# A change to a kernel

A Trainium2 kernel in raw Bass. Each change is traced through the code before it is run; then its result is given, and at the end why.

## The inputs

From the reference program:

~~~python
kernel_name = 'mk_xattn_ffn_d4_seqx_r8_74d624'
~~~

The reference program's inputs, by name, type and shape:

~~~text
x: float32 [64, 128, 128]
ctx_1024: float32 [64, 120, 128]
mask_BxS2_bf0: bool [64, 120]
mask_1x1xSxS2_ik0: int32 [1, 1, 128, 120]
L0_xattn_Wq: float32 [128, 128]
L0_xattn_bq: float32 [128]
L0_xattn_Wk: float32 [128, 128]
L0_xattn_bk: float32 [128]
L0_xattn_Wv: float32 [128, 128]
L0_xattn_bv: float32 [128]
L0_xattn_Wo: float32 [128, 128]
L0_xattn_bo: float32 [128]
L0_ffn_prototypes: float32 [32, 128]
L0_ffn_B: float32 [32, 16, 128]
L0_ffn_A: float32 [32, 128, 16]
L0_ffn_bias: float32 [32, 128]
L0_ffn_temp: float32 []
L1_xattn_wq: float32 [128, 128]
L1_xattn_bq: float32 [128]
L1_xattn_wk: float32 [128, 128]
L1_xattn_bk: float32 [128]
L1_xattn_wv: float32 [128, 128]
L1_xattn_bv: float32 [128]
L1_xattn_wo: float32 [128, 128]
L1_xattn_bo: float32 [128]
L1_ffn_shared_up: float32 [2, 64, 128]
L1_ffn_shared_down: float32 [2, 128, 64]
L1_ffn_routed_up: float32 [16, 64, 128]
L1_ffn_routed_down: float32 [16, 128, 64]
L1_ffn_router_w: float32 [16, 128]
L2_xattn_W_q: float32 [128, 128]
L2_xattn_b_q: float32 [128]
L2_xattn_W_k: float32 [128, 128]
L2_xattn_b_k: float32 [128]
L2_xattn_W_v: float32 [128, 128]
L2_xattn_b_v: float32 [128]
L2_xattn_W_o: float32 [128, 128]
L2_xattn_b_o: float32 [128]
L2_ffn_wg: float32 [128, 8]
L2_ffn_w1: float32 [8, 128, 512]
L2_ffn_b1: float32 [8, 512]
L2_ffn_w2: float32 [8, 512, 128]
L2_ffn_b2: float32 [8, 128]
L3_xattn_Wq: float32 [128, 128]
L3_xattn_Wk: float32 [128, 128]
L3_xattn_Wv: float32 [128, 128]
L3_xattn_Wo: float32 [128, 128]
L3_ffn_ln1_scale: float32 [128]
L3_ffn_ln1_shift: float32 [128]
L3_ffn_wq: float32 [128, 128]
L3_ffn_wk: float32 [128, 128]
L3_ffn_wv: float32 [128, 128]
L3_ffn_wo: float32 [128, 128]
L3_ffn_bo: float32 [128]
L3_ffn_ln2_scale: float32 [128]
L3_ffn_ln2_shift: float32 [128]
L3_ffn_gate_w: float32 [128, 8]
L3_ffn_w1: float32 [8, 128, 256]
L3_ffn_w2: float32 [8, 128, 256]
L3_ffn_w3: float32 [8, 256, 128]
~~~

## The kernel

This version passes the check below. Parts that the changes do not touch are left out, as marked.

~~~python
from contextlib import ExitStack
import concourse.bass as bass
import numpy as np
from concourse import mybir
F32 = mybir.dt.float32
BF16 = mybir.dt.bfloat16
F32R = mybir.dt.float32r
U8 = mybir.dt.uint8
I32 = mybir.dt.int32
ALU = mybir.AluOpType
ACT = mybir.ActivationFunctionType
AX = mybir.AxisListType
P = 128
D = 128
NB = 64
GB = 4
NG = NB // GB
GT = GB * P
NH = 16
HD = D // NH
KC = 120
STRIDE = 4
KCLS = KC // STRIDE
# ... lines 24 to 51 left out
    def sb(name, shape, dt=F32):
        return stack.enter_context(nc.sbuf_tensor(name, shape, dt))
    def ps(name, shape, dt=F32):
        return stack.enter_context(nc.psum_tensor(name, shape, dt))
    def sem(name):
        handle = stack.enter_context(nc.semaphore(name))
        numbers.append(handle.num)
        return handle
# ... lines 60 to 123 left out
        sb, ps, sem = allocator(nc, stack)
# ... lines 125 to 146 left out
        sb, ps, sem = allocator(nc, stack)
# ... lines 148 to 165 left out
                    for b in range(i * NB // PARTS, (i + 1) * NB // PARTS):
                        nc.scalar.activation(R.x[:, b, :], R.x[:, b, :], ACT.Identity, scale=norm.rstd[:, b:b + 1],
                                             bias=shift[:, b:b + 1]).then_inc(y_ready, 1)
            @block.vector
            def _(dve):
                norm.vector(dve)
                nc.vector.scalar_tensor_tensor(shift[:], norm.mean[:], -1.0, norm.rstd[:], ALU.mult,
                                               ALU.mult).then_inc(shift_ready, 1)
                for b in range(NB):
                    dve.wait_ge(y_ready, b + 1)
                    nc.vector.bn_stats(R.stats[:, b, :], R.x[:, b, :]).then_inc(R.stats_done, 1)
def attention_phase(nc, R, I, name, wq, wk, wv, wo, bq=None, bk=None, bv=None, bo=None, hepos=False,
                    own_keys=False, mask=None, causal=None, pad=None, ln=None):
    packed = not hepos
    TR = 3 * 32
    LN_SLOTS = (0, 0, 0, 0) if own_keys else (1, 1, 2, 2)
    SUM_SLOT, STATS_SLOTS = 7, (10, 11, 14, 15)
    TURN, VALUES, RECIP, OUTPUT = (3, 4, 5, 7) if packed else (2, 3, 3, 4)
    KN = P if own_keys else KC
    U = 1 if hepos else 4
    S = GB * U
    W = 4 * KN
    steps_of = ["ht", "k", "q", "v"] if own_keys else ["k", "ht", "q", "v"]
    slot_of = dict(zip(steps_of, (0, 1, 2, 3) if U == 1 else (0, 4, 8 if mask is not None else 7, 13) if not own_keys else (1, 4, 8, 13)))
    with ExitStack() as stack:
        sb, ps, sem = allocator(nc, stack)
        n_ = lambda s: f"{name}_{s}"
        norm = Norm(nc, R, sb, sem, name)
        Wq, Wk, Wv, Wo = (sb(n_(s), [P, D]) for s in ("wq", "wk", "wv", "wo"))
        cols = sb(n_("cols"), [P, 6])
        bvb = sb(n_("bv"), [P, GB * D]) if bv is not None else None
        if bo is not None:
            bor = sb(n_("bo"), [1, D])
            bo_terms = sb(n_("bo_terms"), [1, 3, D], BF16)
            bo3 = sb(n_("bo3"), [P, D], BF16)
        H = sb(n_("h"), [P, GB, D])
        HT = [sb(n_(f"ht{i}"), [P, GT]) for i in range(2)]
        QT = [sb(n_(f"qt{i}"), [P, GT]) for i in range(1 if packed else 2)]
        KT = [sb(n_(f"kt{i}"), [P, GB, KN]) for i in range(1 if packed else 2)]
# ... lines 205 to 215 stand in the diff
        PR = [sb(n_(f"p{i}"), [P, W]) for i in range(4)]
        PT = [sb(n_(f"pt{i}"), [P, 4 * P]) for i in range(4)]
        MX = [sb(n_(f"mx{i}"), [P, 16 if hepos else 4]) for i in range(2)]
        RD = sb(n_("rd"), [P, P])
        CT = [sb(n_(f"ct{i}"), [P, P]) for i in range(2)]
        SC = [ps(n_(f"sc{i}"), [P, 512]) for i in range(2)]
        TP = [ps(n_(f"tp{i}"), [P, 512]) for i in range(2)]
        PJ = ps(n_("pj"), [P, 512])
        ND = [ps(n_(f"nd{i}"), [P, 4, P]) for i in range(2)]
        OUT = ps(n_("out"), [P, GB, D])
        if pad is not None:
            padu = sb(n_("padu"), [1, NB * KC], U8)
            padb = sb(n_("padb"), [1, NB, KC], BF16)
        if mask is not None:
            mski = sb(n_("mski"), [P, KC], I32)
            keep = sb(n_("keep"), [P, KC])
            some = sb(n_("some"), [P, 1])
            diag = sb(n_("diag"), [P, P], BF16)
            qfac = sb(n_("qfac"), [P, P])
        if mask is not None or causal is not None:
            addm = sb(n_("addm"), [P, KN], BF16)
        v_biased = sem(n_("v_biased"))
        weights_in = sem(n_("weights_in"))
        bo_split, bo3_zero, bo3_in = (sem(n_(s)) for s in ("bo_split", "bo3_zero", "bo3_in"))
# ... lines 240 to 245 stand in the diff
        psum_done = {s: sem(n_(f"{s}_psum")) for s in steps_of}
        ready = {s: sem(n_(f"{s}_ready")) for s in steps_of}
        km_ready = [sem(n_(f"km_ready{i}")) for i in range(4)]
        if packed:
            high_ready = {s: sem(n_(f"{s}_high_ready")) for s in "kq"}
            low_ready = {s: sem(n_(f"{s}_low_ready")) for s in "kq"}
            k3_in = [sem(n_(f"k3_in{i}")) for i in range(4)]
            q3_in = [sem(n_(f"q3_in{i}")) for i in range(4)]
        sc_ready, mx_ready, sub_ready, exp_ready = (sem(n_(s)) for s in ("sc_ready", "mx_ready", "sub_ready", "exp_ready"))
        tp_ready, pt_ready, pv_done = (sem(n_(s)) for s in ("tp_ready", "pt_ready", "pv_done"))
        rd_ready, ct_ready, o_done, x_added = (sem(n_(s)) for s in ("rd_ready", "ct_ready", "o_done", "x_added"))
        n_first = 2 + (bk is not None)
        n_weights = 3 + sum(a is not None for a in (bq, bo, mask, causal, pad)) + (GB if bv is not None else 0)
        n_weights += 2 * (ln is not None) + hepos
        n_prep = (bq is not None) + (pad is not None) + (5 if mask is not None else 0)
        def class_keys(pool, g, par):
            pool.wait_ge(ready["k"], g + 1)
            at_least(pool, sc_ready, (g - 1) * S)
            for j in range(4):
                nc.gpsimd.tensor_tensor(
                    KM[par][:, :, 0, j * KC:(j + 1) * KC].rearrange("p b (c k) -> p b c k", k=KCLS),
                    KT[par][:].rearrange("p b (c k) -> p b c k", k=KCLS),
                    slots[:, j, :].unsqueeze(1).unsqueeze(3).to_broadcast([P, GB, STRIDE, KCLS]),
                    ALU.mult).then_inc(km_ready[j], 1)
        def masked_keys(eng, v, g, par, units):
            at_least(eng, sc_ready, (g - 1) * S)
# ... lines 272 to 279 stand in the diff
            return bass.AP(a.tensor, a.offset, [list(a.ap[0]), [128, GB * 4], [40, 4], [1, 8]])
        with nc.Block() as block:
            @block.sync
            def _(sp):
                def ctx_load(g, par):
                    at_least(sp, psum_done["v"], g - 1)
                    sp.dma_start(CTX[par][:], I["ctxT"][:, bass.ds(g * GB, GB), :]).then_inc(ctx_in[par], 16)
# ... lines 287 to 293 stand in the diff
                    sp.dma_start(t[:], w).then_inc(weights_in, 16)
                for c, v in ((0, bq),) + (((3, ln[0]), (4, ln[1])) if ln else ()):
                    if v is not None:
                        sp.dma_start(cols[:, c:c + 1], v.rearrange("(p a) -> p a", a=1)).then_inc(weights_in, 16)
                if bv is not None:
                    for j in range(GB):
                        sp.dma_start(bvb[:, j * D:(j + 1) * D],
                                     v_broadcast(bv)).then_inc(weights_in, 16)
                if bo is not None:
                    sp.dma_start(bor[:], bo.rearrange("(a p) -> a p", a=1)).then_inc(weights_in, 16)
                if mask is not None:
                    sp.dma_start(mski[:], mask).then_inc(weights_in, 16)
                if causal is not None:
                    sp.dma_start(addm[:], causal).then_inc(weights_in, 16)
                if pad is not None:
                    sp.dma_start(padu[:], pad).then_inc(weights_in, 16)
                if hepos:
                    sp.dma_start(DM[0:KC, 0, :], I["classes"]).then_inc(weights_in, 16)
                def stack_first():
                    sp.wait_ge(low_ready["k"], 1)
                    for i in range(4):
                        for term, part in enumerate((HIGH, LOW, HIGH)):
                            sp.dma_start(K3[32 * term:32 * term + 32, i, :, :].rearrange("p b k -> p (b k)"),
                                         part["k"][32 * i:32 * i + 32, :].bitcast(F32)).then_inc(k3_in[i], 16)
                    sp.wait_ge(low_ready["q"], 1)
                    for i in (2, 3):
                        for term, part in enumerate((HIGH, HIGH, LOW)):
                            sp.dma_start(QR[0][32 * term:32 * term + 32, i, :].bitcast(F32),
                                         part["q"][32 * i:32 * i + 32, :].bitcast(F32)).then_inc(q3_in[i], 16)
                def stack_terms(g, par):
                    sp.wait_ge(low_ready["k"], g + 1)
                    for i in range(4):
                        at_least(sp, km_ready[i], g)
                        for term, part in enumerate((HIGH, LOW, HIGH)):
                            sp.dma_start(K3[32 * term:32 * term + 32, i, :, :].rearrange("p b k -> p (b k)"),
                                         part["k"][32 * i:32 * i + 32, :].bitcast(F32)).then_inc(k3_in[i], 16)
                    sp.wait_ge(low_ready["q"], g + 1)
                    for i in range(4):
                        at_least(sp, sc_ready, (g - 2) * S + (GB - 1) * U + i + 1)
                        for term, part in enumerate((HIGH, HIGH, LOW)):
                            sp.dma_start(QR[par][32 * term:32 * term + 32, i, :].bitcast(F32),
                                         part["q"][32 * i:32 * i + 32, :].bitcast(F32)).then_inc(q3_in[i], 16)
                if bo is not None:
                    sp.wait_ge(bo_split, 5)
                    sp.wait_ge(bo3_zero, 1)
                    for i in range(3):
                        sp.dma_start(bo3[i:i + 1, :], bo_terms[:, i, :]).then_inc(bo3_in, 16)
                if own_keys:
                    groups_loop(sp, lambda g, par, first, last: stack_first() if first else stack_terms(g, par), 3)
                    return
                ctx_load(1, 1)
                if hepos:
                    def pair(g):
                        ctx_load(g + 2, 0)
                        ctx_load(g + 3, 1)
                    pairs_loop(sp, NG - 2, pair)
                    return
                stack_first()
                def pair(g):
                    ctx_load(g + 2, 0)
                    stack_terms(g + 1, 1)
                    ctx_load(g + 3, 1)
                    stack_terms(g + 2, 0)
                pairs_loop(sp, NG - 2, pair)
                stack_terms(NG - 1, 1)
            @block.gpsimd
            def _(pool):
                if bo is not None:
                    nc.gpsimd.memset(bo3[:], 0.0).then_inc(bo3_zero, 1)
                for t in VM:
                    nc.gpsimd.memset(t[:], 0.0).then_inc(prep_pool, 1)
                if hepos:
                    pool.wait_ge(keys_first_in, 16 * n_first)
                    class_keys(pool, 0, 0)
                    groups_loop(pool, lambda g, par, first, last: None if last else class_keys(pool, g + 1, 1 - par))
                    return
                nc.gpsimd.memset(DM[:], 0.0).then_inc(prep_pool, 1)
                pool.wait_ge(prep_pool, 3)
                for i in range(4):
                    nc.gpsimd.memset(DM[:, i, 8 * i:8 * i + 8], 1.0).then_inc(prep_pool, 1)
                pool.wait_ge(keys_first_in, 16 * n_first)
                def low_part(step, g):
                    src = QT[0][:] if step == "q" else KT[0][:].rearrange("p b k -> p (b k)")
                    for i in range(4):
                        at_least(pool, (k3_in if step == "k" else q3_in)[i], 48 * g)
                    pool.wait_ge(high_ready[step], g + 1)
                    nc.gpsimd.tensor_tensor(LOW[step][:], src, HIGH[step][:].bitcast(F32),
                                            ALU.subtract).then_inc(low_ready[step], 1)
                def prepare(g, par):
                    low_part("k", g)
                    masked_keys(pool, nc.gpsimd, g, par, (0,))
                    low_part("q", g)
                    masked_keys(pool, nc.gpsimd, g, par, (1, 2, 3))
                def group(g, par, first, last):
# ... lines 388 to 393 stand in the diff
            def _(dve):
                v = nc.vector
                norm.vector(dve)
                dve.wait_ge(weights_in, 16 * n_weights)
                done = 0
                if bq is not None:
                    v.tensor_scalar(cols[:, 2:3], cols[:, 0:1], SCALE, None, ALU.mult).then_inc(prep, 1)
                    done += 1
                if pad is not None:
                    v.tensor_scalar(padb[0:1, :, :], padu[0:1, :].rearrange("p (b k) -> p b k", k=KC), FAR, None,
                                    ALU.mult).then_inc(prep, 1)
                    done += 1
                if mask is not None:
                    v.tensor_scalar(keep[:], mski[:], 0.0, None, ALU.not_equal).then_inc(prep, 1)
                    v.tensor_scalar(addm[:], mski[:], 0.0, -1.0e9, ALU.is_equal, ALU.mult).then_inc(prep, 1)
                    done += 2
                    dve.wait_ge(prep, done)
                    v.tensor_reduce(some[:], keep[:], AX.X, ALU.max).then_inc(prep, 1)
                    dve.wait_ge(prep, done + 1)
                    v.tensor_scalar(diag[:], R.ident[:], some[:, 0:1], None, ALU.mult).then_inc(prep, 1)
                    dve.wait_ge(f_psum, 1)
                    v.tensor_scalar(qfac[:], OUT[:, 0, :], SCALE, None, ALU.mult).then_inc(prep, 1)
                    done += 3
                    dve.wait_ge(prep, done)
                def ln_group(g):
                    at_least(dve, psum_done["ht"], g)
                    norm.apply(dve, g, H).then_inc(h_ready, 1)
                def ln_sequence(g, j):
                    at_least(dve, psum_done["ht"], g)
                    ins = norm.apply_one(dve, g, j, H)
                    if j == GB - 1:
                        ins.then_inc(h_ready, 1)
                def q_evict(g, par):
                    dve.wait_ge(psum_done["q"], g + 1)
                    at_least(dve, low_ready["q"], g)
                    o = QT[0][:].rearrange("p (b t) -> p b t", b=GB)
                    i = PJ[:].rearrange("p (b t) -> p b t", b=GB)
                    f = qfac[:].unsqueeze(1).to_broadcast([P, GB, P])
                    v.scalar_tensor_tensor(o, i, cols[:, 0:1], f, ALU.add, ALU.mult).then_inc(ready["q"], 1)
                def v_evict(g, par, first):
                    dve.wait_ge(psum_done["v"], g + 1)
                    if first:
                        dve.wait_ge(prep_pool, 2)
                    src = PJ[0:KN, :]
                    if hepos:
                        o = VM[par][0:KN, :, :].rearrange("p b (i c) -> p (b i) c", c=32)
                        cm = DM[0:KN, 0, :].unsqueeze(1).to_broadcast([KN, GB * 4, 32])
                        s = src.rearrange("p (b c) -> p b c", c=32)
                        v.tensor_tensor(s, s, bvb[0:KN, :].rearrange("p (b c) -> p b c", c=32),
# ... lines 443 to 445 left out
                    else:
                        v.tensor_tensor(diagonal(VM[par]), src.rearrange("p (b i d) -> p b i d", i=4, d=8),
                                        bvb[0:KN, :].rearrange("p (b i d) -> p b i d", i=4, d=8),
                                        ALU.add).then_inc(ready["v"], 1)
                def softmax_shift(g, s, between=()):
                    n = g * S + s
                    sc, mx = SC[s % 2], MX[s % 2]
                    k = KCLS if hepos else KN
                    heads = W // k
                    view = sc[:, 0:W].rearrange("p (h k) -> p h k", k=k)
# ... lines 456 to 461 left out
                    v.tensor_tensor(PR[s % 4][:].rearrange("p (h k) -> p h k", k=k), view,
                                    mx[:].unsqueeze(2).to_broadcast([P, heads, k]),
                                    ALU.subtract).then_inc(sub_ready, 1)
                def reciprocals(b, bt):
                    dve.wait_ge(pv_done, b * U + U)
# ... lines 467 to 483 left out
                def of_sequence(f, g, u):
                    f(g * GB + u // U, (u // U) % GB)
                def evicts(g, s, par):
                    if mask is not None and slot_of["q"] == s:
                        q_evict(g, par)
                    if bv is not None and slot_of["v"] == s:
                        v_evict(g, par, False)
                def work_at(g, s, par, first, last):
                    steps = []
                    u = s - RECIP
                    if (u + 1) % U == 0 and not (first and u < 0):
                        steps.append(lambda: of_sequence(reciprocals, g, u))
                        if U == 1:
                            steps.append(lambda: of_sequence(normalise, g, u))
                    if U > 1 and u % U == 0 and not (first and u <= 0):
                        steps.append(lambda: of_sequence(normalise, g, u - 1))
                    if not last:
                        if U > 1:
                            steps += [lambda j=j: ln_sequence(g + 1, j) for j in range(GB) if LN_SLOTS[j] == s]
                        steps.append(lambda: evicts(g + 1, s, 1 - par))
                    if not first:
                        if U == 1:
                            if s == 3:
                                steps.append(lambda: add_out(g - 1))
                        elif s == SUM_SLOT:
                            steps.append(lambda: add_sum(g - 1))
                        else:
                            steps += [lambda j=j: statistics(g - 1, j) for j in range(GB) if STATS_SLOTS[j] == s]
                    return steps
                def group(g, par, first, last):
                    for s in range(S):
                        work = work_at(g, s, par, first, last)
                        if U == 1 and s == 0 and not last:
                            ln_group(g + 1)
                        softmax_shift(g, s, () if U == 1 else work)
                        if U == 1:
                            for f in work:
                                f()
                    if last:
                        for u in range(S - RECIP, S):
                            if (u + 1) % U == 0:
                                of_sequence(reciprocals, g, u)
# ... lines 526 to 531 stand in the diff
                        if i < 2:
                            dve.wait_ge(bo_split, 2 * i + 1)
                            v.tensor_tensor(bor[:], bor[:], bo_terms[:, i, :], ALU.subtract).then_inc(bo_split, 1)
                            dve.wait_ge(bo_split, 2 * i + 2)
                if mask is not None:
                    q_evict(0, 0)
                if packed:
                    dve.wait_ge(high_ready["q"], 1)
                    v.tensor_tensor(LOW["q"][:], QT[0][:], HIGH["q"][:].bitcast(F32), ALU.subtract).then_inc(low_ready["q"], 1)
                if bv is not None:
# ... lines 542 to 548 stand in the diff
                a = nc.scalar
                norm.scalar(act)
                act.wait_ge(keys_first_in, 16 * n_first)
                def high_part(step, g):
                    src = QT[0][:] if step == "q" else KT[0][:].rearrange("p b k -> p (b k)")
                    act.wait_ge(ready[step], g + 1)
                    for i in range(4):
                        at_least(act, (k3_in if step == "k" else q3_in)[i], 48 * g)
                    a.activation(HIGH[step][:], src, ACT.Copy).then_inc(high_ready[step], 1)
                def evict(step, g, par):
                    if (step == "v" and bv is not None) or (step == "q" and mask is not None):
                        return
                    act.wait_ge(psum_done[step], g + 1)
                    pj = PJ
                    if step == "v":
                        at_least(act, pv_done, (g - 1) * S)
                        a.activation(diagonal(VM[par]), pj[0:KN, :].rearrange("p (b i d) -> p b i d", i=4, d=8),
                                     ACT.Copy).then_inc(ready[step], 1)
                        return
                    if step == "ht":
                        if ln:
                            ins = a.activation(HT[par][:], pj[:], ACT.Identity, scale=cols[:, 3:4], bias=cols[:, 4:5])
                        else:
                            ins = a.activation(HT[par][:], pj[:], ACT.Copy)
                    elif step == "q":
                        if packed:
                            at_least(act, low_ready["q"], g)
                        q_out = QT[0 if packed else par][:]
                        if bq is not None:
                            ins = a.activation(q_out, pj[:], ACT.Identity, scale=SCALE, bias=cols[:, 2:3])
                        else:
                            ins = a.activation(q_out, pj[:], ACT.Copy, scale=SCALE)
                    else:
                        if packed:
                            at_least(act, low_ready["k"], g)
                        else:
                            at_least(act, km_ready[3], g - 1)
                        k_in = pj[:, 0:W].rearrange("p (b k) -> p b k", k=KN)
                        k_out = KT[0 if packed else par][:]
                        if bk is not None:
# ... lines 589 to 596 left out
                def turned(g, s):
# ... lines 598 to 600 left out
                    a.activation(PT[s % 4][0:KN, :], TP[s % 2][0:KN, :], ACT.Copy).then_inc(pt_ready, 1)
                def group(g, par, first, last):
                    for s in range(S):
# ... lines 604 to 606 left out
                        if not last:
                            for step in steps_of:
                                if slot_of[step] == s:
                                    evict(step, g + 1, 1 - par)
                                    if packed and step in "kq":
# ... lines 612 to 615 left out
                for step in steps_of:
# ... lines 617 to 622 left out
                    if packed and step in "kq":
                        high_part(step, 0)
                    if packed and step == "v":
                        act.wait_ge(low_ready["q"], 1)
                        for i in (0, 1):
                            for term, part in enumerate((HIGH, HIGH, LOW)):
                                act.dma_start(QR[0][32 * term:32 * term + 32, i, :].bitcast(F32),
                                              part["q"][32 * i:32 * i + 32, :].bitcast(F32)).then_inc(q3_in[i], 16)
                groups_loop(act, group, 3 if U == 1 else 1)
            @block.tensor
            def _(pe):
                t = nc.tensor
                pe.wait_ge(keys_first_in, 16 * n_first)
                def project(step, g, par):
                    pj = PJ
                    n = steps_of.index(step)
                    at_least(pe, ready[steps_of[n - 1]], g + 1 if n else g)
                    if step == "ht":
                        pe.wait_ge(h_ready, g + 1)
                        for j in range(GB):
                            last = t.transpose(pj[:, j * P:(j + 1) * P], H[:, j, :], R.ident[:])
                    elif step == "q":
                        pe.wait_ge(ready["ht"], g + 1)
                        last = t.matmul(pj[:], Wq[:], HT[par][:], start=True, stop=True)
                    elif step == "k":
                        keys_there(g, par)
                        src = HT[par][:] if own_keys else CTX[par][:].rearrange("p b k -> p (b k)")
                        last = t.matmul(pj[:, 0:W], Wk[:], src, start=True, stop=True)
                    else:
                        keys_there(g, par)
                        for j in range(GB):
                            src = HT[par][:, j * P:(j + 1) * P] if own_keys else CTX[par][:, j, :]
                            last = t.matmul(pj[0:KN, j * D:(j + 1) * D], src, Wv[:], start=True, stop=True)
                    last.then_inc(psum_done[step], 1)
                def keys_there(g, par):
                    if own_keys:
                        pe.wait_ge(ready["ht"], g + 1)
                    else:
                        pe.wait_ge(ctx_in[par], ctx_count(g, par))
                def scores(g, s, par):
# ... lines 663 to 668 stand in the diff
                        for slot in range(4):
                            pe.wait_ge(km_ready[slot], g + 1)
                        pe.wait_ge(ready["q"], g + 1)
                    at_least(pe, sub_ready, n - 1)
                    masked = mask is not None or causal is not None or pad is not None
                    queries, keys = ((QR[par][:, i, j * P:(j + 1) * P], KM[par][:, i, j, :]) if packed else
                                     (QT[par][:, j * P:(j + 1) * P], KM[par][:, j, i, :]))
                    last = t.matmul(SC[s % 2][:, 0:W], queries, keys, start=True, stop=not masked)
                    if pad is not None:
                        b = g * GB + j
                        rows = padb[0:1, b, :].unsqueeze(1).to_broadcast([1, 4, KC])
                        last = t.matmul(SC[s % 2][:, 0:W], R.ones_bf[0:1, :], rows, start=False, stop=True)
                    elif masked:
                        last = t.matmul(SC[s % 2][:, 0:W], R.ident_bf[:],
                                        addm[:].unsqueeze(1).to_broadcast([P, 4, KN]), start=False, stop=True)
                    last.then_inc(sc_ready, 1)
                def turn(g, s):
                    n = g * S + s
                    pe.wait_ge(exp_ready, n + 1)
                    at_least(pe, pt_ready, n - 1)
                    for q in range(4):
                        last = t.transpose(TP[s % 2][0:KN, q * P:(q + 1) * P], PR[s % 4][:, q * KN:(q + 1) * KN],
                                           R.ident[:])
                    last.then_inc(tp_ready, 1)
                def values(g, s, par, whats=(0, 1)):
                    n = g * S + s
                    j, i = (s // U) % GB, s % U
                    if s % S == 0:
                        pe.wait_ge(ready["v"], g + s // S + 1)
                    pe.wait_ge(pt_ready, n + 1)
                    if i == 0:
                        at_least(pe, ct_ready, g * GB + s // U - 1)
                    for what in whats:
                        for q in range(4):
                            if what == 1:
                                w = DM[0:KN, i, :]
                            elif hepos:
                                w = VM[par][0:KN, j, 32 * q:32 * q + 32]
                            else:
                                h = 4 * q + i
                                w = VM[par][0:KN, j, 32 * h:32 * h + 32]
                            last = t.matmul(ND[j % 2][32 * q:32 * q + 32, what, :], w,
                                            PT[s % 4][0:KN, q * P:(q + 1) * P],
                                            start=(what == 0 and i == 0), stop=(i == U - 1), skip_group_check=True,
# ... lines 713 to 715 left out
                def output(g, b, bt):
                    pe.wait_ge(ct_ready, b + 1)
                    if bt == 0:
                        at_least(pe, x_added, g)
                        if bo is not None:
                            t.matmul(OUT[:], R.ones_bf[:], bo3[:].unsqueeze(1).to_broadcast([P, GB, D]), start=True,
                                     stop=False, skip_group_check=True)
                    t.matmul(OUT[:, bt, :], CT[bt % 2][:], Wo[:], start=bo is None, stop=True,
                             skip_group_check=True).then_inc(o_done, 1)
                def behind(g, s, par, first):
                    if not (first and s < TURN) and s - TURN < S:
                        turn(g, s - TURN)
                    if U == 1:
                        if not (first and s < VALUES) and s - VALUES < S:
                            values(g, s - VALUES, par if s >= VALUES else 1 - par)
                    elif s % 2 == 1 and not (first and s < VALUES) and s - VALUES < S:
                        two = (s - VALUES - 1, s - VALUES)
                        for what in range(2):
                            for u in two:
                                values(g, u, par if s >= VALUES else 1 - par, (what,))
                    u = s - OUTPUT
                    if not (first and u < 0) and (u + 1) % U == 0:
                        gg = g if u >= 0 else g - 1
                        output(gg, g * GB + u // U, (u // U) % GB)
                def group(g, par, first, last):
                    for s in range(S):
                        scores(g, s, par)
                        behind(g, s, par, first)
                        if not last:
                            for step in steps_of:
                                if slot_of[step] == s:
                                    project(step, g + 1, 1 - par)
                    if last:
                        for s in range(S, S + OUTPUT):
                            behind(g, s, par, False)
                project(steps_of[0], 0, 0)
                pe.wait_ge(weights_in, 16 * n_weights)
                at_least(pe, prep, n_prep - 1 if mask is not None else n_prep)
                if mask is not None:
                    t.matmul(OUT[:, 0, :], R.ones_bf[:], diag[:], start=True, stop=True).then_inc(f_psum, 1)
                for step in steps_of[1:]:
                    project(step, 0, 0)
# ... lines 758 to 763 stand in the diff
                    groups_loop(pe, group, 3 if U == 1 else 1)
def ctx_count(g, par):
    return (g + 2 - par) * 8
def v_broadcast(v):
    return v.rearrange("(a p) -> a p", a=1).to_broadcast([P, D])
class Experts:
    def __init__(self, nc, R, sb, sem, name, E, by_rows=False):
        self.E = E
        self.by_rows = by_rows
        if by_rows:
            self.rows = sb(name + "_rows", [P, NB, ROW])
            self.slots = sb(name + "_slots", [P, 2, NB])
            self.kept = sb(name + "_kept", [P, 2, NB])
            self.weight = sb(name + "_weight", [P, 2, NB])
        else:
            self.ht = sb(name + "_htall", [P, NB * P])
        self.logits = sb(name + "_logits", [P, NB, E])
        self.gates = sb(name + "_gates", [P, NB, E])
def top_choices(nc, v, link, X, cur, scratch, rank, E, k, chosen, each=None):
    m, eq, r = scratch
    bc = lambda a: a.unsqueeze(2).to_broadcast([P, NB, E])
    for it in range(k):
        link(v.tensor_reduce(m[:], cur, AX.X, ALU.max))
        link(v.tensor_tensor(eq[:], cur, bc(m[:]), ALU.is_equal))
        link(v.tensor_tensor(eq[:], eq[:], rank[:].unsqueeze(1).to_broadcast([P, NB, E]), ALU.mult))
        link(v.tensor_reduce(r[:], eq[:], AX.X, ALU.max))
        one = each[it] if each is not None else eq[:]
        link(v.tensor_tensor(one, eq[:], bc(r[:]), ALU.is_equal))
        if it == 0:
            link(v.tensor_copy(chosen, one))
        else:
            link(v.tensor_tensor(chosen, chosen, one, ALU.add))
        if it < k - 1:
            link(v.scalar_tensor_tensor(cur, one, -3.0e38, cur, ALU.mult, ALU.add))
def routing_part(nc, R, I, name, X, kind, wr, loads, extra, splits=()):
    E = X.E
    TOP = {"proto": 2, "shared": 4, "capacity": 2, "swiglu": 2}[kind]
    with ExitStack() as stack:
        sb, ps, sem = allocator(nc, stack)
        n_ = lambda s: f"{name}r_{s}"
# ... lines 804 to 807 left out
        HS = [sb(n_(f"hs{i}"), [P, GT]) for i in range(2)]
# ... lines 809 to 812 left out
        TR = [ps(n_(f"tr{i}"), [P, 512]) for i in range(2)]
# ... lines 814 to 842 left out
        with nc.Block() as block:
            @block.sync
            def _(sp):
                sp.dma_start(WR[:], wr).then_inc(small_in, 16)
                sp.dma_start(rank[:], extra["rank"].to_broadcast([P, E])).then_inc(small_in, 16)
                if kind == "proto":
                    sp.dma_start(temp[:, 0:1], extra["temp"].to_broadcast([P, 1])).then_inc(small_in, 16)
# ... lines 850 to 861 left out
                def keep(g, par):
                    sp.wait_ge(hs_ready, g + 1)
                    sp.dma_start(X.ht[:, bass.ds(g * GT, GT)], HS[par][:]).then_inc(ht_in[par], 16)
# ... lines 865 to 877 left out
            def _(pe):
# ... lines 879 to 883 left out
                def turn(g, par):
                    pe.wait_ge(h_ready, g + 1)
                    at_least(pe, hs_ready, g - 1)
                    for j in range(GB):
                        h = X.rows[:, g * GB + j, 0:D] if X.by_rows else H[par][:, j, :]
                        last = t.transpose(TR[par][:, j * P:(j + 1) * P], h, R.ident[:])
# ... lines 890 to 917 left out
            def _(act):
# ... lines 919 to 921 left out
                def hs(g, par):
# ... lines 923 to 926 left out
                    if kind == "swiglu":
                        ins = a.activation(HS[par][:], TR[par][:], ACT.Identity, scale=lnc[:, 0:1], bias=lnc[:, 1:2])
                    else:
                        ins = a.activation(HS[par][:], TR[par][:], ACT.Copy)
# ... lines 931 to 953 left out
            def _(dve):
# ... lines 955 to 999 left out
                bc = lambda a: a.unsqueeze(2).to_broadcast([P, NB, E])
                L = X.logits
                scratch = (m, eq, r)
                if kind == "proto":
                    dve.wait_ge(x2_ready, NB)
                    link(v.tensor_copy(eq[:], psq[:].unsqueeze(1).to_broadcast([P, NB, E])))
# ... lines 1006 to 1033 left out
                if kind == "capacity":
# ... lines 1035 to 1039 left out
                    for i in range(2):
# ... lines 1041 to 1053 left out
                        if i == 1:
                            link(v.tensor_tensor(total[1][:], total[1][:],
                                                 run[0][:, NB - 1, :].unsqueeze(1).to_broadcast([P, NB, E]), ALU.add))
# ... lines 1057 to 1059 left out
                        link(v.tensor_tensor(total[i][:], total[i][:], first[:].unsqueeze(1).to_broadcast([P, NB, E]),
                                             ALU.add))
                        link(v.tensor_tensor(total[i][:], total[i][:], one[i][:], ALU.mult))
                        link(v.tensor_reduce(X.slots[:, i, :], total[i][:], AX.X, ALU.add))
# ... lines 1064 to 1071 left out
def gated_rows_phase(nc, R, I, name, kind):
# ... lines 1073 to 1076 left out
    TERMS = 96 // E
    K3 = TERMS * E
    LAG = 2 if kind == "proto" else 3
    COPY_UNIT, SUM_UNIT, ADD_UNIT = (2, 3, 3) if kind == "proto" else (3, 4, 5)
    with ExitStack() as stack:
        sb, ps, sem = allocator(nc, stack)
        n_ = lambda s: f"{name}_{s}"
# ... lines 1084 to 1086 left out
        SEL = sb(n_("sel"), [K3, BL - UNG, P], BF16)
        loads = [(SEL[:], I[n_("sel")])]
        if kind == "proto":
            BI = sb(n_("bias"), [K3, D])
            BI3 = [sb(n_(f"bias{i}"), [K3, D], BF16) for i in range(3)]
# ... lines 1092 to 1097 left out
        GS = [sb(n_(f"gs{i}"), [P, GB, K3], BF16) for i in range(2)]
        G3T = [sb(n_(f"g3t{i}"), [K3, GT], BF16) for i in range(2)]
        XH = [sb(n_(f"xh{i}"), [P, GT], F32R) for i in range(2)]
        XL = [sb(n_(f"xl{i}"), [P, GT], F32R) for i in range(2)]
        A = [sb(n_(f"a{i}"), [P, GT]) for i in range(2)]
        AG = [sb(n_(f"ag{i}"), [P, GT]) for i in range(2)]
        AH = [sb(n_(f"ah{i}"), [P, GT], F32R) for i in range(AR)]
        AL = [sb(n_(f"al{i}"), [P, GT], F32R) for i in range(AR)]
        YS = [sb(n_(f"ys{i}"), [P, GT]) for i in range(2)]
        PU = [ps(n_(f"pu{i}"), [P, 512]) for i in range(2)]
        PG = [ps(n_(f"pg{i}"), [P, 512]) for i in range(2)]
        PO = [ps(n_(f"po{i}"), [P, GT]) for i in range(2)]
        PT3 = ps(n_("pt3"), [K3, GT], BF16)
# ... lines 1111 to 1125 left out
        with nc.Block() as block:
# ... lines 1127 to 1159 left out
            def _(dve):
                v = nc.vector
                def split_inputs(g, par):
                    src = X.ht[:, bass.ds(g * GT, GT)]
# ... lines 1164 to 1314 left out
def gated_outputs_phase(nc, R, I, name, kind, out=None):
# ... lines 1316 to 1318 left out
    two = kind == "swiglu"
# ... lines 1320 to 1322 left out
    K3 = 96
    with ExitStack() as stack:
        sb, ps, sem = allocator(nc, stack)
        n_ = lambda s: f"{name}_{s}"
# ... lines 1327 to 1330 left out
        SEL = sb(n_("sel"), [K3, E, P], BF16)
# ... lines 1332 to 1340 left out
        GS = [sb(n_(f"gs{i}"), [P, GB, K3]) for i in range(2)]
        G3T = [sb(n_(f"g3t{i}"), [K3, GT], BF16) for i in range(2)]
        XH = [sb(n_(f"xh{i}"), [P, GT], F32R) for i in range(2)]
        XL = [sb(n_(f"xl{i}"), [P, GT], F32R) for i in range(2)]
        A = [sb(n_(f"a{i}"), [P, GT]) for i in range(2)]
        AH = [sb(n_(f"ah{i}"), [P, GT], F32R) for i in range(4)]
        AL = [sb(n_(f"al{i}"), [P, GT], F32R) for i in range(4)]
        S = [sb(n_(f"s{i}"), [P, GT]) for i in range(2)] if two else None
        YG = [sb(n_(f"yg{i}"), [P, GT]) for i in range(2)]
        YA = [sb(n_(f"ya{i}"), [P, GT]) for i in range(2)]
        GX = [sb(n_(f"gx{i}"), [P, GT]) for i in range(2)]
        PU = [ps(n_(f"pu{i}"), [P, 512]) for i in range(2)]
        PV = [ps(n_(f"pv{i}"), [P, 512]) for i in range(2)] if two else None
        PY = [ps(n_(f"py{i}"), [P, GT]) for i in range(2)]
        PG = ps(n_("pg"), [P, GT])
# ... lines 1356 to 1368 left out
        with nc.Block() as block:
# ... lines 1370 to 1417 left out
            def _(dve):
                v = nc.vector
                def split_inputs(g, par):
                    src = X.ht[:, bass.ds(g * GT, GT)]
# ... lines 1422 to 1498 left out
            def _(act):
# ... lines 1500 to 1514 left out
                def gates_in(g, par):
                    act.wait_ge(Z["gt_psum"], g + 1)
                    at_least(act, Z["ge_ready"], (g - 1) * E)
                    a.activation(G3T[par][:], PT[0:K3, :, :].rearrange("p b t -> p (b t)"),
# ... lines 1519 to 1542 left out
            def _(pe):
# ... lines 1544 to 1568 left out
                def gates_turn(g, par):
                    pe.wait_ge(Z["gs_ready"], g + 1)
                    at_least(pe, Z["x_added"], g - 1)
                    for j in range(GB):
                        last = t.transpose(PT[0:K3, j, :], GS[par][:, j, :], R.ident[:])
# ... lines 1574 to 1597 left out
def dispatched_experts_phase(nc, R, I, name):
    E = E2
    HB = 4
    TR = 512
    NT = E * CAP // TR
    N = NT * HB
    LAG = 2
    with ExitStack() as stack:
        sb, ps, sem = allocator(nc, stack)
        n_ = lambda s: f"{name}_{s}"
# ... lines 1608 to 1619 left out
        XH = [sb(n_(f"xh{i}"), [P, TR], F32R) for i in range(2)]
        XL = [sb(n_(f"xl{i}"), [P, TR], F32R) for i in range(2)]
        A = [sb(n_(f"a{i}"), [P, TR]) for i in range(2)]
        AH = [sb(n_(f"ah{i}"), [P, TR], F32R) for i in range(3)]
        AL = [sb(n_(f"al{i}"), [P, TR], F32R) for i in range(3)]
        YS = sb(n_("ys"), [P, TR])
        YO = [sb(n_(f"yo{i}"), [P, 4, D]) for i in range(2)]
        PU = [ps(n_(f"pu{i}"), [P, TR]) for i in range(2)]
        PY = [ps(n_(f"py{i}"), [P, TR]) for i in range(2)]
        PX = [ps(n_(f"px{i}"), [P, TR]) for i in range(2)]
# ... lines 1630 to 1637 left out
        tile_of = lambda rows, t: rows[t * TR:(t + 1) * TR, :].rearrange("(p r) d -> p r d", r=4)
# ... lines 1639 to 1644 left out
        with nc.Block() as block:
# ... lines 1646 to 1683 left out
            def _(dve):
# ... lines 1685 to 1700 left out
                v.tensor_tensor(spare[:], spare[:], X.slots[:], ALU.add).then_inc(index, 1)
# ... lines 1702 to 1809 left out
        sb, ps, sem = allocator(nc, stack)
# ... lines 1811 to 1839 left out
def laid_out(inputs):
    a = {k: np.asarray(v) for k, v in inputs.items()}
    c = np.ascontiguousarray
    order = np.arange(KC).reshape(KCLS, STRIDE).T.reshape(-1)
# ... lines 1844 to 1851 left out
    for n in ("Wq", "bq", "Wk", "bk", "Wv", "bv", "Wo", "bo"):
        r[f"L0_xattn_{n}"] = a[f"L0_xattn_{n}"]
        if n[0] == "W":
# ... lines 1855 to 1892 left out
    r["slots"] = (np.arange(96)[:, None] % 32 // HD == np.arange(4)[None, :]).astype(np.float32)
    head = np.arange(P) // HD
    r["slot_classes"] = ((head[:, None, None] // 4 == np.arange(4)[:, None]) &
                         (head[:, None, None] % 4 == np.arange(STRIDE))).astype(np.float32)
# ... lines 1897 to 1911 left out
    arrays, I = {}, {}
    for name, a in laid_out(inputs).items():
        arrays["in_" + name] = a
        I[name] = nc.dram_tensor("in_" + name, a.shape, mybir.dt.from_np(a.dtype), kind="ExternalInput").ap()
# ... lines 1916 to 1919 left out
~~~

## The check

Each version is built for the chip and then run in the instruction-level simulator with its race detector on. The run must end, and the outputs must be finite and agree with the reference within bounds. A version can fail by a data race, a semaphore race, a deadlock, NaN or inf, wrong values, a read of memory that it has not written, or a refusal by the build. The simulator fills memory that was never written with NaN and refuses most reads of bytes that still belong to an earlier tile. The race detector takes semaphore waits and drains, with what follows from them, as order. Queue order serves between TensorE's matmuls and transposes, except in the row-tile case below; on another engine it does not order a compute instruction's write after an earlier compute instruction's read, whatever the distance. It also counts as data races, when nothing orders them, two engines on one PSUM bank and 32-partition quadrant, reads included; two matmuls from different row tiles of one tiling mode into one bank and quadrant; and two Pool instructions in which different Q7 cores both read or both write the same 16 partitions, the cores being counted from each operand's start partition. A wait on an engine's compute instruction covers its earlier compute instructions. Most reads of SBUF or PSUM bytes last written under another tensor's name are refused, padding included.

## Change 1, to the kernel above

~~~diff
--- before.py
+++ after.py
@@ -205,11 +205,11 @@
         if packed:
             HIGH = {"k": sb(n_("kh"), [P, GB * KN], F32R), "q": sb(n_("qh"), [P, GT], F32R)}
             LOW = {"k": sb(n_("kl"), [P, GB * KN], F32R), "q": sb(n_("ql"), [P, GT], F32R)}
-            K3 = sb(n_("k3"), [TR, 4, GB, KN])
-            QR = [sb(n_(f"qr{i}"), [TR, 4, GT], F32R) for i in range(2)]
+            K3 = sb(n_("k3"), [P, 4, GB, KN])
+            QR = [sb(n_(f"qr{i}"), [P, 4, GT], F32R) for i in range(2)]
         CTX = [sb(n_(f"ctx{i}"), [P, GB, KN]) for i in range(2)] if not own_keys else None
-        slots = sb(n_("slots"), [TR, 4] if packed else [P, 4, STRIDE])
-        KM = [sb(n_(f"km{i}"), [TR, 4, GB, W], F32R) if packed else sb(n_(f"km{i}"), [P, GB, U, W]) for i in range(2)]
+        slots = sb(n_("slots"), [P, 4] if packed else [P, 4, STRIDE])
+        KM = [sb(n_(f"km{i}"), [P, 4, GB, W], F32R) if packed else sb(n_(f"km{i}"), [P, GB, U, W]) for i in range(2)]
         VW = D if hepos else NH * 32
         VM = [sb(n_(f"vm{i}"), [P, GB, VW]) for i in range(2)]
         DM = sb(n_("dm"), [P, 4, 32])
@@ -240,6 +240,7 @@
         keys_first_in = sem(n_("keys_first_in"))
         prep = sem(n_("prep"))
         prep_pool = sem(n_("prep_pool"))
+        keys_empty, queries_empty = sem(n_("keys_empty")), sem(n_("queries_empty"))
         f_psum = sem(n_("f_psum"))
         ctx_in = [sem(n_(f"ctx_in{i}")) for i in range(2)]
         h_ready, h_used = sem(n_("h_ready")), sem(n_("h_used"))
@@ -272,8 +273,8 @@
             for i in units:
                 eng.wait_ge(k3_in[i], 48 * (g + 1))
                 v.tensor_tensor(KM[par][:, i, :, :].rearrange("p b (j k) -> p b j k", k=KN),
-                                K3[:, i, :, :].unsqueeze(2).to_broadcast([TR, GB, 4, KN]),
-                                slots[:].unsqueeze(1).unsqueeze(3).to_broadcast([TR, GB, 4, KN]),
+                                K3[:, i, :, :].unsqueeze(2).to_broadcast([P, GB, 4, KN]),
+                                slots[:].unsqueeze(1).unsqueeze(3).to_broadcast([P, GB, 4, KN]),
                                 ALU.mult).then_inc(km_ready[i], 1)
         def diagonal(vm):
             a = vm[0:KN, :, :]
@@ -287,7 +288,8 @@
                 sp.dma_start(Wk[:], wk).then_inc(keys_first_in, 16)
                 if bk is not None:
                     sp.dma_start(cols[:, 1:2], bk.rearrange("(p a) -> p a", a=1)).then_inc(keys_first_in, 16)
-                sp.dma_start(slots[:], I["slots" if packed else "slot_classes"]).then_inc(keys_first_in, 16)
+                sp.dma_start(slots[0:TR] if packed else slots[:],
+                             I["slots" if packed else "slot_classes"]).then_inc(keys_first_in, 16)
                 if not own_keys:
                     ctx_load(0, 0)
                 for t, w in ((Wq, wq), (Wv, wv), (Wo, wo)):
@@ -388,6 +390,7 @@
                     if not last:
                         prepare(g + 1, 1 - par)
                 low_part("k", 0)
+                pool.wait_ge(keys_empty, 2)
                 masked_keys(pool, nc.gpsimd, 0, 0, (0, 2))
                 groups_loop(pool, group)
             @block.vector
@@ -526,6 +529,10 @@
                                 of_sequence(normalise, g, u)
                         add_out(g)
                 ln_group(0)
+                if packed:
+                    v.memset(K3[TR:P], 0.0).then_inc(keys_empty, 1)
+                    v.memset(slots[TR:P], 0.0).then_inc(keys_empty, 1)
+                    v.memset(QR[0][TR:P].bitcast(F32), 0.0).then_inc(queries_empty, 1)
                 if bo is not None:
                     for i in range(3):
                         v.tensor_copy(bo_terms[:, i, :], bor[:]).then_inc(bo_split, 1)
@@ -542,7 +549,9 @@
                     v_evict(0, 0, True)
                 if packed:
                     dve.wait_ge(keys_first_in, 16 * n_first)
+                    dve.wait_ge(keys_empty, 2)
                     masked_keys(dve, v, 0, 0, (1, 3))
+                    v.memset(QR[1][TR:P].bitcast(F32), 0.0).then_inc(queries_empty, 1)
                 groups_loop(dve, group, 3 if U == 1 else 1)
             @block.scalar
             def _(act):
@@ -663,6 +672,8 @@
                     n = g * S + s
                     j, i = s // U, s % U
                     if packed and j == 0:
+                        if i == 0 and par == 1:
+                            pe.wait_ge(queries_empty, 2)
                         pe.wait_ge(km_ready[i], g + 1)
                         pe.wait_ge(q3_in[i], 48 * (g + 1))
                     if hepos and s == 0:
@@ -758,6 +769,8 @@
                 pe.wait_ge(prep_pool, 2 if hepos else 7)
                 if bo is not None:
                     pe.wait_ge(bo3_in, 48)
+                if packed:
+                    pe.wait_ge(queries_empty, 1)
                 if own_keys:
                     groups_in_full(group)
                 else:
~~~

### Trace

1. The diff, in order.
 - Hunk 1: `K3`, `QR`, `slots` and `KM` in the packed form grow from 96 partitions (`TR`) to 128 (`P`). Free sizes are unchanged.
 - Hunk 2: two semaphores are added, `keys_empty` and `queries_empty`, in every attention phase.
 - Hunk 3: `masked_keys` broadcasts over `P` partitions.
 - Hunk 4: the load of `slots` targets `slots[0:TR]` when packed.
 - Hunk 5: Pool waits `keys_empty` >= 2 before its first `masked_keys`.
 - Hunk 6: after `ln_group(0)`, VectorE memsets rows 96..127 of `K3`, `slots` and `QR[0]`.
 - Hunk 7: VectorE waits `keys_empty` >= 2 before its units 1 and 3, then memsets rows 96..127 of `QR[1]`.
 - Hunk 8: PE waits `queries_empty` >= 2 at i == 0, j == 0, par == 1.
 - Hunk 9: PE waits `queries_empty` >= 1 before the group loop.

2. Space and shapes. The Bass allocator reserves a tensor's bytes on all 128 partitions even when it names fewer, so 96 to 128 rows costs nothing per partition. `KM[par][:, i, :, :]` is now [128, GB, 4*KN], matching `[P, GB, 4, KN]` for `K3` and `slots`. Rearranges touch free dims only, so all three operands agree. The `slots` source is built by `np.arange(96)` against 4 columns, [96, 4], and the destination `slots[0:TR]` is [96, 4]. In the hepos form the full tensor is still loaded from `slot_classes`. The sizes close.

3. Who writes rows 96..127 of `K3`? `stack_first` and `stack_terms` write `K3[32 * term:32 * term + 32, i, ...]`, terms 0 to 2, rows 0..95. The only writer above is `v.memset(K3[TR:P], 0.0)`, which covers all four i and all GB*KN columns. That happens once and later DMAs never touch those rows. `slots[TR:P]` has the same shape of cover, all 4 columns. Could the memsets race with the DMAs? The partition ranges are disjoint: 96..127 against 0..95.

4. First readers of those rows on Pool. Order there is `low_part("k", 0)`, `pool.wait_ge(keys_empty, 2)`, then units 0 and 2. Value 2 needs both memsets, each adding 1 on VectorE. The lower rows of `slots` come under `keys_first_in`, already waited, and those of `K3` under `k3_in[i]` >= 48. Later groups on Pool stand behind the same wait. Closed.

5. First readers on VectorE. The same engine writes and then reads. The Trainium skill, on the Vector engine, says its DRAIN does not make a same-engine read-after-write safe and a semaphore is needed. `dve.wait_ge(keys_empty, 2)` precedes `masked_keys(dve, v, 0, 0, (1, 3))`, so the read is ordered.

6. Values in `KM` rows 96..127: 0 * 0 = 0 for every unit. `KM[0]` gets units 0 and 2 from Pool and 1 and 3 from VectorE; `KM[1]` at g = 1 gets all four from `prepare`. Every write now spans 128 rows, so no row of `KM` read by a matmul is unwritten. PE waits `km_ready[i]` >= g + 1 at j == 0 for each i. Overwrite of `KM[par]` is held by `sc_ready` >= (g-1)*S, as that wait covers the whole matmul whatever its row count. Do Pool's operands put different cores on one slice? All start at partition 0, and core k keeps its own 16 partitions. Cores 6 and 7 now take part with the same mapping. No conflict.

7. `QR` rows 96..127. Matmuls read `QR[par][:, i, j * P:(j + 1) * P]` over 128 rows. For g = 0, par 0: `pe.wait_ge(queries_empty, 1)` stands before both loop forms. For g = 1, par 1: s = 0 gives j = 0, i = 0, so the wait for 2 comes before the first matmul on `QR[1]`; s = 1, 2, 3 follow on the same queue. For a middle pair and the last group (g = 63/4 = 15, par 1) the value remains 2 and passes at once. The SP and ACT DMAs write terms in rows 0..95 only, so the zeros survive. Stationary 0 against moving 0 adds 0 to the score. Values are unchanged and no NaN enters.

8. Can different increments meet the wait for 1? `queries_empty` is raised only by the `QR[0]` memset and later by the `QR[1]` memset, both on VectorE. Its queue is strict FIFO as the Trainium skill states, and the second also stands behind VectorE's waits on `keys_empty` and `k3_in`, while `QR[0]`'s zeroing precedes them. Could the second increment be the one that meets 1? For own-key and cross forms alike, the intervening `dve.wait_ge(high_ready["q"], 1)` and later instructions sit between. The two increments are ordered on one engine and a wait on an engine's compute instruction covers its earlier compute ones. `keys_empty` is waited only at its final total, 2.

9. Deadlock. Does VectorE reach the memsets without Pool's `keys_empty` wait? Before them are `norm.vector`, `weights_in`, `prep`, with a mask `f_psum`, and `ln_group(0)`, where `at_least(..., g)` has 0. `f_psum` comes from PE after project "k", needing loads and `prep` only; hunk 9's wait is later on PE. Nothing there needs `masked_keys`. VectorE's units 1 and 3 need `k3_in`, from SP after `low_ready["k"]`, which Pool raises before its new wait. The `QR[1]` memset precedes VectorE's loop, and PE's g = 0 does not need 2. `prep_pool` reaches 7 before Pool's new wait. No cycle.

10. Legality. The memsets start at partition 96 and cover 32 rows, one quadrant, in SBUF at 4-byte alignment. Is `QR[...].bitcast(F32)` as a memset output accepted beside an F32R matmul read? The DMAs already use such a view of this tensor for writing, and zero is the same in either format. A builder rule that singles out compute producers of F32R bytes is not in the printed lines; the Trainium skill does not say. This remains an open but small risk. Semaphores: two more per phase against the 256 on the core, of which some are reserved, with handles recorded in `numbers` by `sem`; the clearing lines are left out.

11. Weighing. No fault is certain or possible from the printed order. The riskiest new access is the first 128-row read of `QR[1]` at g = 1, closed by `pe.wait_ge(queries_empty, 2)` at par == 1, i == 0. Next is the first read of `K3` and `slots` above row 95, closed by both waits on `keys_empty`. The forecast is a pass, with leftover doubt on the F32R view of the memsets.

Verdict before the run: it passes the check (chance of passing: 88 in 100).

### Result

The version passed the check. It also gave the right result on a Trainium2 chip.

## Why change 1 passed

A near version failed with a data race:

~~~text
RaceCondition: Serialization hazard (Pool instruction with Q7 core 0 writing SBUF partitions 96-111 then Pool instruction with Q7 core 6 writing SBUF partitions 96-111): the earlier instruction is Pool instruction #96 and engine Pool is only synchronized with Pool instructions through #93 when the current instruction issues; two Q7 cores both reading, or both writing, the same 16 SBUF partitions at the same time can corrupt data and hang the Pool engine (seen on trn2 hardware). Make the Pool engine wait for the earlier instruction's completion before it issues the current one.
Earlier instruction:
[cut]
~~~

From that version to this one:

~~~diff
--- before.py
+++ after.py
@@ -361,8 +361,4 @@
             @block.gpsimd
             def _(pool):
-                if packed:
-                    nc.gpsimd.memset(K3[TR:P], 0.0).then_inc(keys_empty, 1)
-                    nc.gpsimd.memset(slots[TR:P], 0.0).then_inc(keys_empty, 1)
-                    nc.gpsimd.memset(QR[0][TR:P].bitcast(F32), 0.0).then_inc(queries_empty, 1)
                 if bo is not None:
                     nc.gpsimd.memset(bo3[:], 0.0).then_inc(bo3_zero, 1)
@@ -397,5 +393,4 @@
                 pool.wait_ge(keys_empty, 2)
                 masked_keys(pool, nc.gpsimd, 0, 0, (0, 2))
-                nc.gpsimd.memset(QR[1][TR:P].bitcast(F32), 0.0).then_inc(queries_empty, 1)
                 groups_loop(pool, group)
             @block.vector
@@ -535,4 +530,8 @@
                         add_out(g)
                 ln_group(0)
+                if packed:
+                    v.memset(K3[TR:P], 0.0).then_inc(keys_empty, 1)
+                    v.memset(slots[TR:P], 0.0).then_inc(keys_empty, 1)
+                    v.memset(QR[0][TR:P].bitcast(F32), 0.0).then_inc(queries_empty, 1)
                 if bo is not None:
                     for i in range(3):
@@ -553,4 +552,5 @@
                     dve.wait_ge(keys_empty, 2)
                     masked_keys(dve, v, 0, 0, (1, 3))
+                    v.memset(QR[1][TR:P].bitcast(F32), 0.0).then_inc(queries_empty, 1)
                 groups_loop(dve, group, 3 if U == 1 else 1)
             @block.scalar
~~~

The easiest place to break is the zeroing of rows 96..127, since Pool's own operands start at partition 0. By the settled rule and the message, Q7 cores are counted from an operand's start partition: a Pool `memset` starting at 96 puts core 0 on 96-111, while a 128-row operand starting at 0 puts core 6 there.

The near version issued `nc.gpsimd.memset(K3[TR:P], 0.0)`, its two companions and the `QR[1]` memset on Pool. The message names such a pair: core 0 writing 96-111, then core 6 writing the same, with Pool synchronized only through #93 and the earlier instruction being #96. It does not name the lines. The likely pair is one of the leading memsets and a following start-0 memset of `bo3` or `VM`.

Here `v.memset(K3[TR:P], 0.0)` and the others run on VectorE, so the printed Pool compute operands all start at partition 0 and each core keeps its slice. The fills still need completion waits before their first readers, and both versions have them: here `pool.wait_ge(keys_empty, 2)` orders Pool behind VectorE and `dve.wait_ge(keys_empty, 2)` orders VectorE behind its own memsets for `K3` and `slots`, and PE's waits on `queries_empty` for 1 and then 2 guard `QR[0]` and `QR[1]`.

The trace in hindsight. The forecast was right. Step 6 decided it for the Q7 hazard ("All start at partition 0"), with steps 4, 5 and 7 closing the first reads of the new rows.

Step 7 is false in "g = 63/4 = 15": the last group is NG - 1 = 64/4 - 1 = 15, and 63/4 is 15.75; the parity and the wait are unaffected.

Step 10 left open whether a memset through `bitcast(F32)` on an F32R tensor is accepted, and rested on left-out lines for semaphore clearing. The pass settles both for the simulator, and the right result on the chip covers this version there. The trace did not say that the same memsets on Pool would have raced.

To carry over. When a change widens Pool operands that start at partition 0 to 128 rows and adds fills of only rows 96..127, check which engine runs the fills: on Pool, start partition 96 puts core 0 on rows that core 6 otherwise serves. If the fills run on another engine, check a completion wait before each first reader.
